# Sharing the softmax row-sum additions of the attention pass between GpSimd and VectorE

A Trainium2 kernel in raw Bass, reviewed for correctness before it was run.

## The reference

~~~python
import numpy as np
import jax
import jax.numpy as jnp
def _softmax(x, axis=-1):
    return jax.nn.softmax(x, axis=axis)
def _gelu(x):
    return jax.nn.gelu(x, approximate=True)
def _silu(x):
    return jax.nn.silu(x)
def _sigmoid(x):
    return jax.nn.sigmoid(x)
def _layernorm(x, axis=-1, eps=1e-05):
    m = jnp.mean(x, axis=axis, keepdims=True)
    v = jnp.var(x, axis=axis, keepdims=True)
    return (x - m) / jnp.sqrt(v + eps)
def _scatter_add(tgt, idx, src, axis=0):
    return tgt.at[idx].add(src)
def _segment_sum(src, seg, n):
    return jax.ops.segment_sum(src, seg, n)
kernel_name = 'mk_seq_preln_d1_jaxref_r2_c3366b'
def setup_inputs(seed: int=0):
    np.random.seed(seed)
    _w = jnp.asarray
    def _L0_attn_setup():
        import jax, jax.numpy as jnp
        import numpy as np
        RSQRT2 = 2 ** (-0.5)
        B, S, D_IN = (2, 2048, 512)
        H, D_HEAD = (8, 64)
        QK_DIM = H * D_HEAD
        V_DIM = H * D_HEAD
        OUT_DIM = D_IN
        LN_EPS = 1e-05
        def _layernorm(y, gamma, beta):
            mu = jnp.mean(y, axis=-1, keepdims=True)
            var = jnp.mean(jnp.square(y - mu), axis=-1, keepdims=True)
            return (y - mu) * jax.lax.rsqrt(var + LN_EPS) * gamma + beta
        key = jax.random.key(seed)
        ks = jax.random.split(key, 8)
        def lecun(k, fan_in, shape):
            return jax.random.normal(k, shape, dtype=jnp.float32) * (1.0 / np.sqrt(fan_in))
        return {'x': jax.random.normal(ks[0], (B, S, D_IN), dtype=jnp.float32), 'W_qk': lecun(ks[1], D_IN, (D_IN, 2 * QK_DIM)), 'b_qk': jnp.zeros((2 * QK_DIM,), jnp.float32), 'W_v': lecun(ks[2], D_IN, (D_IN, V_DIM)), 'b_v': jnp.zeros((V_DIM,), jnp.float32), 'W_out': lecun(ks[3], V_DIM, (V_DIM, OUT_DIM)), 'b_out': jnp.zeros((OUT_DIM,), jnp.float32), 'ln_gamma': jnp.ones((OUT_DIM,), jnp.float32), 'ln_beta': jnp.zeros((OUT_DIM,), jnp.float32)}
    _L0_attn_in = _L0_attn_setup()
    def _L0_ffn_setup():
        import jax, jax.numpy as jnp
        import numpy as np
        DIM = 512
        def _reference_tuple_inner(x, W_r, W_k, W_v, mu_r, mu_k):
            B, T, C = x.shape
            x_prev = jnp.concatenate([jnp.zeros((B, 1, C), x.dtype), x[:, :-1, :]], axis=1)
            xr = mu_r * x + (1.0 - mu_r) * x_prev
            xk = mu_k * x + (1.0 - mu_k) * x_prev
            r = jax.nn.sigmoid(jnp.einsum('btc,dc->btd', xr, W_r))
            k = jnp.einsum('btc,dc->btd', xk, W_k)
            k_act = jnp.square(jax.nn.relu(k))
            out = r * jnp.einsum('btc,dc->btd', k_act, W_v)
            new_state = x[:, -1, :]
            return (out, new_state)
        key = jax.random.key(seed)
        ks = jax.random.split(key, 6)
        B, T, C = (8, 1024, DIM)
        x = jax.random.normal(ks[0], (B, T, C), dtype=jnp.float32)
        s = 1.0 / np.sqrt(C)
        W_r = jax.random.uniform(ks[1], (C, C), jnp.float32, -s, s)
        W_k = jax.random.uniform(ks[2], (C, C), jnp.float32, -s, s)
        W_v = jax.random.uniform(ks[3], (C, C), jnp.float32, -s, s)
        mu_r = jax.random.uniform(ks[4], (C,), jnp.float32)
        mu_k = jax.random.uniform(ks[5], (C,), jnp.float32)
        return {'x': x, 'W_r': W_r, 'W_k': W_k, 'W_v': W_v, 'mu_r': mu_r, 'mu_k': mu_k}
    _L0_ffn_in = _L0_ffn_setup()
    _d = {'L0_attn_x': _L0_attn_in['x'], 'L0_attn_W_qk': _L0_attn_in['W_qk'], 'L0_attn_b_qk': _L0_attn_in['b_qk'], 'L0_attn_W_v': _L0_attn_in['W_v'], 'L0_attn_b_v': _L0_attn_in['b_v'], 'L0_attn_W_out': _L0_attn_in['W_out'], 'L0_attn_b_out': _L0_attn_in['b_out'], 'L0_attn_ln_gamma': _L0_attn_in['ln_gamma'], 'L0_attn_ln_beta': _L0_attn_in['ln_beta'], 'L0_ffn_W_r': _L0_ffn_in['W_r'], 'L0_ffn_W_k': _L0_ffn_in['W_k'], 'L0_ffn_W_v': _L0_ffn_in['W_v'], 'L0_ffn_mu_r': _L0_ffn_in['mu_r'], 'L0_ffn_mu_k': _L0_ffn_in['mu_k']}
    _x0 = _d['L0_attn_x']
    _d['L0_attn_x'] = jax.random.normal(jax.random.fold_in(jax.random.key(seed), 1), (8, 1024, 512), dtype=_x0.dtype)
    del _x0
    return _d
def reference(L0_attn_x, L0_attn_W_qk, L0_attn_b_qk, L0_attn_W_v, L0_attn_b_v, L0_attn_W_out, L0_attn_b_out, L0_attn_ln_gamma, L0_attn_ln_beta, L0_ffn_W_r, L0_ffn_W_k, L0_ffn_W_v, L0_ffn_mu_r, L0_ffn_mu_k):
    def _L0_attn_ref(x, W_qk, b_qk, W_v, b_v, W_out, b_out, ln_gamma, ln_beta):
        import jax, jax.numpy as jnp
        import numpy as np
        RSQRT2 = 2 ** (-0.5)
        B, S, D_IN = (2, 2048, 512)
        H, D_HEAD = (8, 64)
        QK_DIM = H * D_HEAD
        V_DIM = H * D_HEAD
        OUT_DIM = D_IN
        LN_EPS = 1e-05
        def _layernorm(y, gamma, beta):
            mu = jnp.mean(y, axis=-1, keepdims=True)
            var = jnp.mean(jnp.square(y - mu), axis=-1, keepdims=True)
            return (y - mu) * jax.lax.rsqrt(var + LN_EPS) * gamma + beta
        b, s, _ = x.shape
        scale = D_HEAD ** (-0.5)
        qk = x @ W_qk + b_qk
        qk = qk.reshape(b, s, H, D_HEAD, 2)
        q, k = (qk[..., 0], qk[..., 1])
        v = (x @ W_v + b_v).reshape(b, s, H, D_HEAD)
        sim = jnp.einsum('bihd,bjhd->bhij', q, k) * scale
        attn = jax.nn.softmax(sim, axis=-1)
        o = jnp.einsum('bhij,bjhd->bihd', attn, v)
        o = o.reshape(b, s, V_DIM)
        y = _layernorm(o @ W_out + b_out, ln_gamma, ln_beta)
        return (y + x) * RSQRT2
    def _L0_ffn_ref(x, W_r, W_k, W_v, mu_r, mu_k):
        import jax, jax.numpy as jnp
        import numpy as np
        DIM = 512
        def _reference_tuple_inner(x, W_r, W_k, W_v, mu_r, mu_k):
            B, T, C = x.shape
            x_prev = jnp.concatenate([jnp.zeros((B, 1, C), x.dtype), x[:, :-1, :]], axis=1)
            xr = mu_r * x + (1.0 - mu_r) * x_prev
            xk = mu_k * x + (1.0 - mu_k) * x_prev
            r = jax.nn.sigmoid(jnp.einsum('btc,dc->btd', xr, W_r))
            k = jnp.einsum('btc,dc->btd', xk, W_k)
            k_act = jnp.square(jax.nn.relu(k))
            out = r * jnp.einsum('btc,dc->btd', k_act, W_v)
            new_state = x[:, -1, :]
            return (out, new_state)
        return _reference_tuple_inner(x, W_r, W_k, W_v, mu_r, mu_k)[0]
    x = L0_attn_x
    x = x + _L0_attn_ref(_layernorm(x, axis=-1), L0_attn_W_qk, L0_attn_b_qk, L0_attn_W_v, L0_attn_b_v, L0_attn_W_out, L0_attn_b_out, L0_attn_ln_gamma, L0_attn_ln_beta)
    x = x + _L0_ffn_ref(_layernorm(x, axis=-1), L0_ffn_W_r, L0_ffn_W_k, L0_ffn_W_v, L0_ffn_mu_r, L0_ffn_mu_k)
    return x
_drawn_inputs = setup_inputs
def setup_inputs(seed=0):
    import zlib
    import numpy as np
    out = dict(_drawn_inputs(seed))
    spreads = {'L0_attn_b_qk': (0.0, 0.493),
     'L0_attn_b_v': (0.0, 0.1),
     'L0_attn_b_out': (0.0, 0.1),
     'L0_attn_ln_gamma': (1.0, 0.2),
     'L0_attn_ln_beta': (0.0, 0.1)}
    factors = {'L0_ffn_W_r': 5.355, 'L0_ffn_mu_r': 8.0}
    for name, (base, spread) in spreads.items():
        noise = np.random.default_rng([zlib.crc32(name.encode()), seed]).standard_normal(out[name].shape)
        drawn = base * np.exp(spread * noise) if base else spread * noise
        out[name] = jnp.asarray(drawn.astype(out[name].dtype))
    for name, factor in factors.items():
        out[name] = (out[name] * factor).astype(out[name].dtype)
    return out
~~~

## The kernel before

This version passed the check below.

Parts that the change does not touch are left out, as marked.

~~~python
from contextlib import ExitStack
import concourse.bass as bass
from concourse import mybir
F32 = mybir.dt.float32
F32R = mybir.dt.float32r
ALU = mybir.AluOpType
ACT = mybir.ActivationFunctionType
AX_X = mybir.AxisListType.X
P = 128
B, T, C = 8, 1024, 512
HEADS, DH = 8, 64
KC = C // P
TT = T // P
HALF = T // 2
V_ROWS = [1, 4, 7, 10]
XHATS = 4
EPS = 1e-5
RSQRT2 = 2.0 ** -0.5
SCALE = DH ** -0.5
def f32(ap):
    return ap.bitcast(F32)
def chunks_of(o_scratch):
# ... lines 23 to 27 left out
def attention_pass(nc, x, w_qk, b_qk, w_v, b_v, w_out, w_r, spare, stage, o_hi_scratch, o_lo_scratch, inv_scratch, ln1_stats,
                   ident):
    with ExitStack() as ctx:
        def sb(name, shape, dt=F32):
            return ctx.enter_context(nc.sbuf_tensor(name, shape, dt))
        def sem(name):
            return ctx.enter_context(nc.semaphore(name))
# ... lines 35 to 46 left out
        v = sb("v", [P, TT, C])
        probs = sb("probs", [P, TT, T])
        acc = sb("acc", [P, T])
        half_max = sb("half_max", [P, TT, 2])
        neg_max = sb("neg_max", [P, TT])
# ... lines 52 to 67 left out
        shift = sb("shift", [P, TT])
        raw_area = probs[:, :, :].rearrange("p a b -> p (a b)")
        wqk_raw = raw_area[:, 0:KC * 2 * C].rearrange("p (k h d s) -> p k h d s", k=KC, h=HEADS, s=2)
        wv_raw = raw_area[:, KC * 2 * C:KC * 3 * C].rearrange("p (k n) -> p k n", k=KC)
        ps_st = [ctx.enter_context(nc.psum_tensor(f"ps_st{i}", [P, T], F32)) for i in range(2)]
        ps_max = [ctx.enter_context(nc.psum_tensor(f"ps_max{i}", [P, HALF], F32)) for i in range(2)]
        ps_o = ctx.enter_context(nc.psum_tensor("ps_o", [P, HALF], F32))
        ps_misc = ctx.enter_context(nc.psum_tensor("ps_misc", [P, HALF], F32))
# ... lines 76 to 123 left out
        scores_done = sem("scores_done")
        exp_done = sem("exp_done")
        acc_done = sem("acc_done")
        sum_done = sem("sum_done")
        pv_done = sem("pv_done")
        sum_copied = sem("sum_copied")
# ... lines 130 to 143 left out
        def turn_bank(t):
            bank = ps_misc if t in (4, 5, 6) else ps_max[1] if t in (1, 3) else ps_max[0]
            return bank[:, :].rearrange("p (k n) -> p k n", k=KC)
        def has_next(b, h, ahead, last):
            return not (last and h + ahead >= HEADS)
        with nc.Block() as block:
# ... lines 150 to 171 left out
                    sp.dma_start(f32(qB[h % 2][DH:DH + 1, :]).rearrange("o (r n) -> o r n", r=TT),
                                 f32(max_row[:, :])).then_inc(max_row_in, 16)
                def square_sums(b, h):
                    sp.wait_ge(sum_copied, 8 * b + h + 1)
                    for half in range(2):
                        sp.dma_start(sums_sq[16 * half:16 * half + 16, :],
                                     sums[DH * half:DH * half + 1, :].rearrange("o (r n) -> o r n", r=16)).then_inc(sums_in, 16)
                def spread_inv(b, h):
                    sp.wait_ge(recip_done, 8 * b + h + 1)
                    sp.dma_start(inv_scratch[h % 2].rearrange("a (r n) -> (a r) n", r=16), inv_sq[:, :]).then_inc(inv_out, 16)
                    sp.wait_ge(inv_out, 128 * b + 16 * h + 16)
                    for half in range(2):
                        sp.dma_start(inv_cols[DH * half:DH * half + DH, :],
                                     inv_scratch[h % 2][half:half + 1, :].broadcast_to([DH, HALF])).then_inc(inv_in, 16)
                def store_o(b, h):
                    sp.wait_ge(oT_lo_done, 8 * b + h + 1)
                    for half in range(2):
                        dims = slice(half * DH, (half + 1) * DH)
                        sp.dma_start(o_hi_scratch[b][half, h, :, :], oT_hi[h % 2][dims, :]).then_inc(oT_free[h % 2], 16)
                        sp.dma_start(o_lo_scratch[b][half, h, :, :], oT[h % 2][dims, :]).then_inc(oT_free[h % 2], 16)
                def head(b, h, last):
                    if h == 2 and not last:
                        sp.wait_ge(xhat_done, 8 * b + 8)
                        for i in range(4):
                            load_x(b + 1, i)
                    if h == 5 and last:
                        sp.wait_ge(xhat_done, 8 * B)
                        sp.dma_start(stage[:, 0], w_out.rearrange("(k p) n -> p k n", p=P)).then_inc(pass2_in, 16)
                        sp.dma_start(stage[:, 1], w_r.rearrange("(k p) n -> p k n", p=P)).then_inc(pass2_in, 16)
                    if has_next(b, h, 1, last):
                        copy_qk(b, h + 1, 0)
                    place_max_row(b, h)
                    if h >= 1:
                        square_sums(b, h - 1)
                    if h >= 2:
                        store_o(b, h - 2)
                    if has_next(b, h, 1, last):
                        copy_qk(b, h + 1, 1)
                    if h >= 1:
                        spread_inv(b, h - 1)
                copy_qk(0, 0, 0)
                copy_qk(0, 0, 1)
                head(0, 0, False)
                head(0, 1, False)
                for b in range(B - 1):
                    for h in range(2, HEADS + 2):
                        head(b, h, False)
                for h in range(2, HEADS):
                    head(B - 1, h, True)
                store_o(B - 1, HEADS - 2)
                store_o(B - 1, HEADS - 1)
                sp.wait_ge(pass2_in, 32)
                for i in range(2):
                    sp.wait_ge(oT_free[i], 16 + 256 * B)
            @block.gpsimd
            def _(pool):
                pool.memset(ident[:, :], 0.0).then_inc(ident_set, 1)
                pool.wait_ge(ident_set, 1)
                pool.affine_select(out=ident[:, :], in_=ident[:, :], compare_op=ALU.not_equal, fill=1.0, base=0,
                                   pattern=[[-1, P]], channel_multiplier=1).then_inc(ident_set, 1)
                pool.memset(neg_half[:, :], -0.5).then_inc(half_set, 1)
                pool.memset(eps[:, :], EPS).then_inc(half_set, 1)
                pool.memset(neg_one[:, :], -1.0).then_inc(half_set, 1)
                pool.wait_ge(half_set, 3)
                def rstd_of(b):
                    pool.wait_ge(bn_done, b)
                    pool.tensor_tensor(rstd[:, :], mean_var[:, :, 1], eps[:, :], ALU.add).then_inc(eps_done, 1)
                    pool.wait_ge(eps_done, b)
                    pool.tensor_tensor(shift[:, :], mean_var[:, :, 0], neg_one[:, :], ALU.mult).then_inc(shift_step, 1)
                    pool.tensor_tensor(rstd[:, :], rstd[:, :], neg_half[:, :], ALU.pow).then_inc(rstd_step, 1)
                    pool.wait_ge(shift_step, b)
                    pool.wait_ge(rstd_step, b)
                    pool.tensor_tensor(shift[:, :], shift[:, :], rstd[:, :], ALU.mult).then_inc(rstd_done, 1)
                def first_rstd_of(i):
                    pair = slice(2 * i, 2 * i + 2)
                    pool.wait_ge(first_bn, i + 1)
                    pool.tensor_tensor(rstd[:, pair], mean_var[:, pair, 1], eps[:, pair], ALU.add).then_inc(first_eps, 1)
                    pool.wait_ge(first_eps, i + 1)
                    pool.tensor_tensor(rstd[:, pair], rstd[:, pair], neg_half[:, pair], ALU.pow).then_inc(first_scaled, 1)
                def add_probs(b, h, j):
                    if j == 1:
                        if h >= 1:
                            pool.wait_ge(sum_done, 8 * b + h)
                        pool.wait_ge(exp_done, 64 * b + 8 * h + 2)
                        pool.tensor_tensor(acc[:, :], probs[:, 0, :], probs[:, 1, :], ALU.add).then_inc(acc_done, 1)
                    else:
                        pool.wait_ge(exp_done, 64 * b + 8 * h + j + 1)
                        pool.wait_ge(acc_done, 56 * b + 7 * h + j - 1)
                        pool.tensor_tensor(acc[:, :], acc[:, :], probs[:, j, :], ALU.add).then_inc(acc_done, 1)
                def normalise_o(b, h):
                    pool.wait_ge(o_copied, 8 * b + h + 1)
                    pool.wait_ge(inv_in, 256 * b + 32 * h + 32)
                    pool.tensor_tensor(oT[h % 2][:, :], oT[h % 2][:, :], inv_cols[:, :], ALU.mult).then_inc(o_done, 1)
                def split_o(b, h):
                    pool.wait_ge(oT_hi_done, 8 * b + h + 1)
                    pool.tensor_tensor(oT[h % 2][:, :].bitcast(F32R), oT[h % 2][:, :], oT_hi[h % 2], ALU.subtract).then_inc(oT_lo_done, 1)
                for i in range(TT // 2):
                    first_rstd_of(i)
                for kc in range(KC):
                    pool.wait_ge(wk_hi_done, kc + 1)
                    pool.tensor_tensor(wqk_lo[:, kc, :, 1, :], wqk_raw[:, kc, :, :, 1], f32(wqk_hi[:, kc, :, 1, :]),
                                       ALU.subtract).then_inc(wk_lo_done, 1)
                pool.wait_ge(wv_hi_done, 1)
                pool.tensor_tensor(wv_lo[:, :, :], wv_raw, f32(wv_hi[:, :, :]), ALU.subtract).then_inc(wv_lo_done, 1)
                def head(b, h, last):
                    if h >= 2:
                        normalise_o(b, h - 2)
                        split_o(b, h - 2)
                    if h == 5 and not last:
                        rstd_of(b + 1)
                    for j in range(1, TT):
                        add_probs(b, h, j)
                head(0, 0, False)
                head(0, 1, False)
                for b in range(B - 1):
                    for h in range(2, HEADS + 2):
                        head(b, h, False)
                for h in range(2, HEADS):
                    head(B - 1, h, True)
                normalise_o(B - 1, HEADS - 2)
                split_o(B - 1, HEADS - 2)
                split_o(B - 1, HEADS - 1)
            @block.vector
            def _(dve):
                dve.memset(ones[:, :], 1.0).then_inc(ones_set, 1)
                for i in range(2):
                    dve.memset(f32(kB[i][DH:DH + 1, :]), 1.0).then_inc(ones_set, 1)
                    dve.memset(oT[i][:, :], 0.0).then_inc(oT_free[i], 16)
                def stats(b, t):
                    dve.wait_ge(x_in[t // 2], 16 * b + 16)
                    dve.bn_stats(bn6[:, t, :], xb[:, t, :]).then_inc(bn_step, 1)
                def aggregate():
                    for t in range(TT):
                        ins = dve.bn_aggr(mean_var[:, t, :], bn6[:, t, :])
                    ins.then_inc(bn_done, 1)
                def keep_stats(b):
                    dve.tensor_copy(ln1_stats[:, slice(b * TT, b * TT + TT), 0], mean_var[:, :, 0])
                    dve.tensor_copy(ln1_stats[:, slice(b * TT, b * TT + TT), 1], rstd[:, :]).then_inc(stats_kept, 1)
                def normalise(b, t):
                    if t >= XHATS:
                        dve.wait_ge(xhatT_done, 8 * b + t - XHATS + 1)
                    dve.tensor_scalar(xhat[t % XHATS][:, :], xb[:, t, :], mean_var[:, t, 0:1], rstd[:, t:t + 1],
                                      ALU.subtract, ALU.mult).then_inc(xhat_done, 1)
                def store_xT_lo(b, t, turned):
                    dve.wait_ge(xT_hi_done, 8 * b + t + 1)
                    cols = slice(t * P, (t + 1) * P)
                    dve.tensor_tensor(xT_lo[:, :, cols], turned, f32(xT_hi[:, :, cols]),
                                      ALU.subtract).then_inc(xT_lo_done, 1)
                def store_qk_lo(b, h, half, ps=ps_misc):
                    dve.wait_ge(qk_hi_done, 16 * b + 2 * h + half + 1)
                    cols = slice(half * HALF, (half + 1) * HALF)
                    i, hd = h % 2, h % HEADS
                    dve.scalar_tensor_tensor(kA[i][0:DH, cols], ps[DH:P, :], bqk[DH:P, hd:hd + 1],
                                             f32(kA[i][DH:P, cols]), ALU.add, ALU.subtract).then_inc(k_lo_done, 1)
                    dve.scalar_tensor_tensor(qB[i][0:DH, cols], ps[0:DH, :], bqk[0:DH, hd:hd + 1],
                                             f32(qA[i][0:DH, cols]), ALU.add, ALU.subtract).then_inc(q_lo_done, 1)
                def store_v(b, t):
                    dve.wait_ge(v_done, 8 * b + t + 1)
                    dve.tensor_tensor(v[:, t, :], v_bank(b, t), bv[:, :], ALU.add).then_inc(v_stored, 1)
                def reduce_max(b, h, first, end):
                    for j in range(first, end):
                        r, kh = rows_of(j)
                        dve.wait_ge(rows_done, 128 * b + 16 * h + j + 1)
                        dve.tensor_reduce(half_max[:, r, kh:kh + 1], ps_max[(j + 1) % 2][:, :], AX_X,
                                          ALU.max).then_inc(max_done, 1)
                def join_max(b, h):
                    dve.wait_ge(max_done, 128 * b + 16 * h + 16)
                    dve.tensor_reduce(neg_max[:, :], half_max[:, :, :], AX_X, ALU.max, negate=True).then_inc(neg_max_done, 1)
                def invert_sums(b, h):
                    dve.wait_ge(sums_in, 256 * b + 32 * h + 32)
                    dve.reciprocal(inv_sq[:, :], sums_sq[:, :]).then_inc(recip_done, 1)
                for i in range(TT // 2):
                    for t in (2 * i, 2 * i + 1):
                        stats(0, t)
                    dve.wait_ge(bn_step, 2 * i + 2)
                    for t in (2 * i, 2 * i + 1):
                        ins = dve.bn_aggr(mean_var[:, t, :], bn6[:, t, :])
                    ins.then_inc(first_bn, 1)
                    if i >= 1:
                        for t in (2 * i - 2, 2 * i - 1):
                            dve.wait_ge(first_scaled, i)
                            normalise(0, t)
                    if i >= 2:
                        for t in (2 * i - 4, 2 * i - 3):
                            store_xT_lo(0, t, first_turns[t % 4])
                dve.wait_ge(first_scaled, TT // 2)
                for t in (TT - 2, TT - 1):
                    normalise(0, t)
                for t in range(TT - 4, TT):
                    store_xT_lo(0, t, first_turns[t % 4])
                for kc in range(KC):
                    dve.wait_ge(wq_hi_done, kc + 1)
                    dve.scalar_tensor_tensor(wqk_lo[:, kc, :, 0, :], wqk_raw[:, kc, :, :, 0], SCALE,
                                             f32(wqk_hi[:, kc, :, 0, :]), ALU.mult, ALU.subtract).then_inc(wq_lo_done, 1)
                dve.wait_ge(b_in, 48)
                dve.tensor_scalar(bqk[0:DH, :], bqk[0:DH, :], SCALE, None, ALU.mult).then_inc(bqk_done, 1)
                keep_stats(0)
                for half in range(2):
                    store_qk_lo(0, 0, half, (ps_misc, ps_o)[half])
                for t in range(4):
                    reduce_max(0, 0, 3 * t, 3 * t + 3)
                    store_v(0, t)
                reduce_max(0, 0, 12, 16)
                join_max(0, 0)
                def plain_head(b, h, last):
                    place = h % HEADS
                    extra = not last
                    if extra and place == 5:
                        dve.wait_ge(bn_step, 8 * b + 16)
                    store_qk_lo(b, h + 1, 0)
                    if extra and 2 <= place <= 4:
                        for t in range(3 * place - 6, min(3 * place - 3, TT)):
                            stats(b + 1, t)
                    if extra and place == 5:
                        aggregate()
                    reduce_max(b, h + 1, 0, 3)
                    store_qk_lo(b, h + 1, 1)
                    reduce_max(b, h + 1, 3, 4)
                    if h >= 1:
                        invert_sums(b, h - 1)
                    reduce_max(b, h + 1, 4, 16)
                    join_max(b, h + 1)
                def late_v_head(b, h):
                    bb = b + h // HEADS
                    store_qk_lo(b, h + 1, 0)
                    reduce_max(b, h + 1, 0, 3)
                    store_qk_lo(b, h + 1, 1)
                    reduce_max(b, h + 1, 3, 4)
                    if h >= 1:
                        invert_sums(b, h - 1)
                    reduce_max(b, h + 1, 4, 7)
                    store_v(bb, 4)
                    reduce_max(b, h + 1, 7, 9)
                    store_v(bb, 5)
                    reduce_max(b, h + 1, 9, 10)
                    store_v(bb, 6)
                    reduce_max(b, h + 1, 10, 12)
                    store_v(bb, 7)
                    reduce_max(b, h + 1, 12, 16)
                    join_max(b, h + 1)
                def turning_head(b, h):
                    store_qk_lo(b, h + 1, 0)
                    for t in range(2):
                        store_xT_lo(b + 1, t, turn_bank(t))
                    store_qk_lo(b, h + 1, 1)
                    for t in range(2, 4):
                        store_xT_lo(b + 1, t, turn_bank(t))
                    reduce_max(b, h + 1, 0, 2)
                    store_xT_lo(b + 1, 4, turn_bank(4))
                    reduce_max(b, h + 1, 2, 4)
                    invert_sums(b, h - 1)
                    reduce_max(b, h + 1, 4, 5)
                    store_xT_lo(b + 1, 5, turn_bank(5))
                    reduce_max(b, h + 1, 5, 7)
                    reduce_max(b, h + 1, 7, 16)
                    join_max(b, h + 1)
                def early_v_head(b, h):
                    store_qk_lo(b, h + 1, 0)
                    for t in range(6, 8):
                        store_xT_lo(b + 1, t, turn_bank(t))
                    reduce_max(b, h + 1, 0, 3)
                    invert_sums(b, h - 1)
                    store_qk_lo(b, h + 1, 1)
                    reduce_max(b, h + 1, 3, 7)
                    store_v(b + 1, 0)
                    reduce_max(b, h + 1, 7, 9)
                    store_v(b + 1, 1)
                    reduce_max(b, h + 1, 9, 11)
                    store_v(b + 1, 2)
                    reduce_max(b, h + 1, 11, 13)
                    store_v(b + 1, 3)
                    reduce_max(b, h + 1, 13, 16)
                    join_max(b, h + 1)
                def head(b, h, last):
                    place = h % HEADS
                    if place == 0:
                        late_v_head(b, h)
                    elif place == 6 and not last:
                        turning_head(b, h)
                    elif place == 7 and not last:
                        early_v_head(b, h)
                    elif place == 7:
                        invert_sums(b, h - 1)
                    else:
                        plain_head(b, h, last)
                head(0, 0, False)
                head(0, 1, False)
                for b in range(B - 1):
                    for h in range(2, HEADS + 2):
                        head(b, h, False)
                for h in range(2, HEADS):
                    head(B - 1, h, True)
                dve.wait_ge(sum_done, 8 * B)
                dve.reciprocal(xhat[0][:, :], ps_max[1][:, :]).then_inc(recip_done, 1)
                dve.wait_ge(recip_done, 8 * B)
                dve.wait_ge(oT_free[1], 16 + 256 * B - 64)
                dve.tensor_tensor(oT[1][:, :], ps_o[:, :], xhat[0][:, :], ALU.mult).then_inc(o_last, 1)
            @block.scalar
            def _(act):
                def split_wqk(kc):
                    act.wait_ge(wqk_in[kc], 16)
                    act.activation(wqk_hi[:, kc, :, 1, :], wqk_raw[:, kc, :, :, 1], ACT.Copy).then_inc(wk_hi_done, 1)
                    act.activation(wqk_hi[:, kc, :, 0, :], wqk_raw[:, kc, :, :, 0], ACT.Copy,
                                   scale=SCALE).then_inc(wq_hi_done, 1)
                def keep_stats(b):
                    act.wait_ge(rstd_done, b)
                    act.activation(ln1_stats[:, slice(b * TT, b * TT + TT), 0], mean_var[:, :, 0], ACT.Copy)
                    act.activation(ln1_stats[:, slice(b * TT, b * TT + TT), 1], rstd[:, :], ACT.Copy).then_inc(stats_kept, 1)
                def normalise(b, t):
                    if t >= XHATS:
                        act.wait_ge(xhatT_done, 8 * b + t - XHATS + 1)
                    act.activation(xhat[t % XHATS][:, :], xb[:, t, :], ACT.Identity, scale=rstd[:, t:t + 1],
                                   bias=shift[:, t:t + 1]).then_inc(xhat_done, 1)
                def store_xT_hi(b, t, turned):
                    act.wait_ge(xhatT_done, 8 * b + t + 1)
                    act.activation(xT_hi[:, :, t * P:(t + 1) * P], turned, ACT.Copy).then_inc(xT_hi_done, 1)
                def store_qk_hi(b, h, half, ps=ps_misc):
                    act.wait_ge(qk_done, 16 * b + 2 * h + half + 1)
                    cols = slice(half * HALF, (half + 1) * HALF)
                    i, hd = h % 2, h % HEADS
                    act.activation(kA[i][DH:P, cols], ps[DH:P, :], ACT.Identity, bias=bqk[DH:P, hd:hd + 1])
                    act.activation(qA[i][0:DH, cols], ps[0:DH, :], ACT.Identity,
                                   bias=bqk[0:DH, hd:hd + 1]).then_inc(qk_hi_done, 1)
                def store_max_row(b, h):
                    act.wait_ge(max_turned, 8 * b + h + 1)
                    act.activation(max_row[:, :], ps_max[0][0:TT, 0:P], ACT.Copy).then_inc(max_row_done, 1)
                def store_sums(b, h):
                    act.wait_ge(sum_done, 8 * b + h + 1)
                    if h >= 1:
                        act.wait_ge(o_done, 8 * b + h)
                    act.activation(sums[:, :], ps_max[1][:, :], ACT.Copy).then_inc(sum_copied, 1)
# ... lines 503 to 506 left out
                def store_o_hi(b, h, done=o_done):
                    act.wait_ge(done, 1 if done is o_last else 8 * b + h + 1)
                    act.activation(oT_hi[h % 2].bitcast(F32R), oT[h % 2][:, :], ACT.Copy).then_inc(oT_hi_done, 1)
                def exponent(b, h, first, end):
                    for j in range(first, end):
                        act.wait_ge(scores_done, 64 * b + 8 * h + j + 1)
                        if h >= 1:
                            act.wait_ge(acc_done, 56 * b + 7 * h - 7 + max(j, 1))
                        act.activation(probs[:, j, :], ps_st[j % 2][:, :], ACT.Exp).then_inc(exp_done, 1)
                for kc in range(KC):
                    for t in (2 * kc, 2 * kc + 1):
# ... lines 518 to 589 left out
                def head(b, h, last):
# ... lines 591 to 595 left out
                    elif place == 7 and not last:
                        early_v_head(b, h)
                    else:
                        plain_head(b, h, not (last and place == 7))
                head(0, 0, False)
# ... lines 601 to 609 left out
            def _(pe):
# ... lines 611 to 659 left out
                def scores(b, h, first, end):
                    for j in range(first, end):
# ... lines 662 to 666 left out
                        if h >= 1 or j >= 2:
                            pe.wait_ge(exp_done, 64 * b + 8 * h + j - 1)
                        tile = slice(j * P, (j + 1) * P)
                        for half in range(2):
# ... lines 671 to 674 left out
                def p_at_v(b, h, first_tile):
# ... lines 676 to 678 left out
                    for j in range(first_tile, first_tile + 4):
                        pe.wait_ge(exp_done, 64 * b + 8 * h + j + 1)
                        for half in range(2):
                            ins = pe.matmul(ps_o[half * DH:(half + 1) * DH, :], v[:, j, hd * DH:(hd + 1) * DH],
                                            probs[:, j, half * HALF:(half + 1) * HALF], start=(j == 0), stop=(j == TT - 1))
                    if first_tile == 4:
                        ins.then_inc(pv_done, 1)
                def sum_rows(b, h, all_max):
                    pe.wait_ge(neg_max_done, all_max)
                    pe.wait_ge(acc_done, 56 * b + 7 * h + 7)
                    for half in range(2):
                        ins = pe.matmul(ps_max[1][half * DH:(half + 1) * DH, :], ones[:, :],
                                        acc[:, half * HALF:(half + 1) * HALF], start=True, stop=True)
                    ins.then_inc(sum_done, 1)
                pe.wait_ge(ident_set, 2)
                for t in range(TT):
# ... lines 695 to 881 left out
                def head(b, h, last):
# ... lines 883 to 889 left out
                    elif place == 7:
                        final_head(b, h)
                    else:
                        plain_head(b, h, last)
                head(0, 0, False)
# ... lines 895 to 900 left out
def mix_pass(nc, x, o_hi_scratch, o_lo_scratch, spare, stage, b_out, gamma, beta, w_k, w_v, mu_r, mu_k, out, ln1_stats, ident):
    with ExitStack() as ctx:
        def sb(name, shape, dt=F32):
            return ctx.enter_context(nc.sbuf_tensor(name, shape, dt))
        def sem(name):
            return ctx.enter_context(nc.semaphore(name))
        CHUNK = T // 2
        NT = CHUNK // P
        CHUNKS = B * 2
        NAMES = ("out", "r", "k", "v")
# ... lines 911 to 941 left out
        bank = [ctx.enter_context(nc.psum_tensor(f"bank{i}", [P, C], F32)) for i in range(8)]
        ps_y, ps_k, ps_r, ps_v = bank[0:2], bank[2:4], bank[4:6], bank[6:8]
        ps_turn = ps_y + ps_r
        WEIGHT_TURNS = [(0, 2), (2, 4), (4, 6), (6, 12)]
# ... lines 946 to 985 left out
        rkv_done = sem("rkv_done")
        sum_done = sem("sum_done")
        out_done = sem("out_done")
        o_hi_view = chunks_of(o_hi_scratch)
# ... lines 990 to 1001 left out
        with nc.Block() as block:
            @block.sync
            def _(sp):
# ... lines 1005 to 1020 left out
                def step(g, par, first, second):
# ... lines 1022 to 1026 left out
                    if second:
                        for t in range(NT):
                            sp.wait_ge(sum_done, 4 * g - 3 + t)
                            sp.dma_start(out_view[g - 1][:, t, :], gate[:, t, :]).then_inc(out_done, 16)
                over_steps(sp, step)
                sp.wait_ge(out_done, 16 * NT * CHUNKS + 16)
            @block.gpsimd
            def _(pool):
# ... lines 1035 to 1038 left out
                def step(g, par, first, second):
                    if first:
                        pool.wait_ge(bn_y, g + 1)
                        pool.tensor_tensor(rstd_y[:, :], mv_y[:, :, 1], eps[:, :], ALU.add).then_inc(eps_step, 1)
                        pool.wait_ge(eps_step, 2 * g + 3)
                        pool.tensor_tensor(rstd_y[:, :], rstd_y[:, :], neg_half[:, :], ALU.pow).then_inc(rstd_y_done, 1)
                        for t in range(NT):
                            pool.wait_ge(res_act, 4 * g + t + 1)
                            pool.tensor_tensor(xc[:, t, :], xc[:, t, :], bet[:, :], ALU.add).then_inc(res_done, 1)
                        pool.wait_ge(bn_2, g + 1)
                        pool.tensor_tensor(rstd_2[:, :], mv_2[:, :, 1], eps[:, :], ALU.add).then_inc(eps_step, 1)
                        pool.wait_ge(eps_step, 2 * g + 4)
                        pool.tensor_tensor(rstd_2[:, :], rstd_2[:, :], neg_half[:, :], ALU.pow).then_inc(rstd_2_done, 1)
                    if second:
                        for t in range(NT):
                            pool.wait_ge(rkv_done, 4 * g - 3 + t)
                            pool.tensor_tensor(gate[:, t, :], gate[:, t, :], x2[1 - par][:, t, :],
                                               ALU.add).then_inc(sum_done, 1)
                over_steps(pool, step)
            @block.vector
            def _(dve):
# ... lines 1060 to 1064 left out
                def residual_scales(g):
# ... lines 1066 to 1071 left out
                    dve.wait_ge(xs_step, 3 * g + 3)
                    dve.tensor_scalar(xs[:, :, 0], xs[:, :, 0], 1.0, None, ALU.add).then_inc(xs_done, 1)
                def store_y(g, t):
                    dve.wait_ge(y_done, 4 * g + t + 1)
                    dve.tensor_tensor(y[:, t, :], ps_y[t % 2][:, :], bo[:, :], ALU.add).then_inc(y_stored, 1)
                    dve.wait_ge(y_stored, 4 * g + t + 1)
                    dve.bn_stats(bn6[:, t, :], y[:, t, :]).then_inc(bn_step, 1)
# ... lines 1079 to 1082 left out
                def residual(g, par, t):
# ... lines 1084 to 1087 left out
                    dve.scalar_tensor_tensor(x2[par][:, t, :], y[:, t, :], rstd_y[:, t:t + 1], xc[:, t, :], ALU.mult,
                                             ALU.add).then_inc(x2_done, 1)
                    dve.wait_ge(x2_done, 4 * g + t + 1)
                    dve.bn_stats(bn6[:, t, :], x2[par][:, t, :]).then_inc(bn2_step, 1)
# ... lines 1092 to 1099 left out
                def mix(g, n):
                    for kc in range(KC):
                        dve.wait_ge(before_done[n], 4 * g + kc + 1)
                        dve.scalar_tensor_tensor(mixed[:, kc, :], lnT[:, kc, 1:CHUNK + 1], mu[n][:, kc:kc + 1],
                                                 mixed[:, kc, :], ALU.mult, ALU.add).then_inc(mixed_done[n], 1)
                def mix_lo(g, n):
                    for kc in range(KC):
# ... lines 1107 to 1116 left out
                for n in "kr":
                    dve.tensor_scalar(mu1[n][:, :], mu[n][:, :], -1.0, 1.0, ALU.mult, ALU.add).then_inc(small_set, 1)
                dve.memset(lnT[:, :, 0:1], 0.0).then_inc(out_done, 16)
                def step(g, par, first, second):
# ... lines 1121 to 1156 left out
                    if first:
                        aggregate(mv_2, bn_2)
                        if par == 1:
                            dve.tensor_copy(lnT[:, :, 0:1], lnT[:, :, CHUNK:CHUNK + 1]).then_inc(prev_done, 1)
                        else:
                            dve.memset(lnT[:, :, 0:1], 0.0).then_inc(prev_done, 1)
                        dve.wait_ge(rstd_2_done, g + 1)
# ... lines 1164 to 1242 left out
            def _(pe):
# ... lines 1244 to 1263 left out
                def step(g, par, first, second):
# ... lines 1265 to 1293 left out
                    if first:
                        for t in range(NT):
# ... lines 1296 to 1298 left out
                            elif second:
                                pe.wait_ge(gate_done, 4 * f + t + 1)
                            else:
                                pe.wait_ge(w_lo_done, 10)
                            for k in range(KC):
# ... lines 1304 to 1311 left out
def seq_preln_block(nc, x, w_qk, b_qk, w_v, b_v, w_out, b_out, gamma, beta, w_r, w_k, w_v2, mu_r, mu_k, out):
    with ExitStack() as ctx:
        ident = ctx.enter_context(nc.sbuf_tensor("ident", [P, P], F32))
        ln1_stats = ctx.enter_context(nc.sbuf_tensor("ln1_stats", [P, B * TT, 2], F32))
        stage = ctx.enter_context(nc.sbuf_tensor("stage", [P, 2, KC, C], F32))
        spare = ctx.enter_context(nc.sbuf_tensor("spare", [P, KC, C], F32))
        o_hi_scratch = nc.dram_tensor("o_hi_scratch", [B, 2, HEADS, DH, HALF], F32, kind="Internal").ap()
        o_lo_scratch = nc.dram_tensor("o_lo_scratch", [B, 2, HEADS, DH, HALF], F32, kind="Internal").ap()
        inv_scratch = nc.dram_tensor("inv_scratch", [2, 2, HALF], F32, kind="Internal").ap()
# ... lines 1321 to 1323 left out
_INS = ["L0_attn_x", "L0_attn_W_qk", "L0_attn_b_qk", "L0_attn_W_v", "L0_attn_b_v", "L0_attn_W_out", "L0_attn_b_out",
        "L0_attn_ln_gamma", "L0_attn_ln_beta", "L0_ffn_W_r", "L0_ffn_W_k", "L0_ffn_W_v", "L0_ffn_mu_r", "L0_ffn_mu_k"]
def kernel(**inputs):
# ... lines 1327 to 1332 left out
    for name in _INS:
        a = _np.ascontiguousarray(inputs[name])
        arrays[f"in_{name}_dram"] = a
        args.append(nc.dram_tensor(f"in_{name}_dram", a.shape, _mybir.dt.from_np(a.dtype), kind="ExternalInput").ap())
    args.append(nc.dram_tensor("out_dram", [B, T, C], F32, kind="ExternalOutput").ap())
# ... lines 1338 to 1341 left out
~~~

## The change

GpSimd adds the eight probability tiles of each head into `acc` in seven steps, and that chain is long. The change hands the first step, `acc = probs[0] + probs[1]`, to VectorE in the plain heads, and GpSimd then starts its chain at tile 2. The new `add_first_probs` keeps the same waits on `sum_done` and `exp_done` and the same increment of `acc_done`, so every other engine's counts stay as they were. It sits after the fifth row-maximum reduction, where its inputs should already be available.

~~~diff
--- before.py
+++ after.py
@@ -278,9 +278,10 @@
                         normalise_o(b, h - 2)
                         split_o(b, h - 2)
                     if h == 5 and not last:
                         rstd_of(b + 1)
-                    for j in range(1, TT):
+                    first = 2 if 1 <= h % HEADS <= 5 else 1
+                    for j in range(first, TT):
                         add_probs(b, h, j)
                 head(0, 0, False)
                 head(0, 1, False)
                 for b in range(B - 1):
@@ -372,8 +373,13 @@
                     reduce_max(0, 0, 3 * t, 3 * t + 3)
                     store_v(0, t)
                 reduce_max(0, 0, 12, 16)
                 join_max(0, 0)
+                def add_first_probs(b, h):
+                    if h >= 1:
+                        dve.wait_ge(sum_done, 8 * b + h)
+                    dve.wait_ge(exp_done, 64 * b + 8 * h + 2)
+                    dve.tensor_tensor(acc[:, :], probs[:, 0, :], probs[:, 1, :], ALU.add).then_inc(acc_done, 1)
                 def plain_head(b, h, last):
                     place = h % HEADS
                     extra = not last
                     if extra and place == 5:
@@ -388,9 +394,11 @@
                     store_qk_lo(b, h + 1, 1)
                     reduce_max(b, h + 1, 3, 4)
                     if h >= 1:
                         invert_sums(b, h - 1)
-                    reduce_max(b, h + 1, 4, 16)
+                    reduce_max(b, h + 1, 4, 5)
+                    add_first_probs(b, h)
+                    reduce_max(b, h + 1, 5, 16)
                     join_max(b, h + 1)
                 def late_v_head(b, h):
                     bb = b + h // HEADS
                     store_qk_lo(b, h + 1, 0)
~~~

## The check

The check is the build for the chip, then a run in the instruction-level simulator with its race detector on. The run must end, and the outputs must be finite and agree with the reference within bounds. The ways it can end:

A. it passes
B. a data race: two accesses to the same memory (SBUF, PSUM or DRAM) that nothing orders, a PSUM bank conflict among them
C. a semaphore race: a wait that different increments can meet, or an increment or clear that is not ordered with a wait and can change what the wait sees
D. deadlock or hang: instructions wait on each other for ever, whether the build finds the cycle, the simulator stops, or the run times out
E. NaN or inf turns up in an output or on the way
F. wrong values: finite, but they differ from the reference by more than the check allows
G. a read of memory that was never written or still holds another tile's data, or an access out of bounds
H. the build refuses the kernel: no space, an operand or instruction that the hardware rules do not allow, or a check of the builder such as low-precision accumulation
I. the chip stops the program with an error

## The review, before the run

The riskiest point is whether both engines agree on which heads moved. The two sides decide it differently. GpSimd uses a formula, `first = 2 if 1 <= h % HEADS <= 5 else 1`. VectorE adds wherever `plain_head` is called.

VectorE dispatch, place by place:
- Place 0 goes to `late_v_head`, which has no add. GpSimd starts at 1, so they agree.
- Places 1 to 5 go to `plain_head`, which adds. GpSimd starts at 2, so they agree. This includes `h = 9` (place 1), where `8 * b + h` still counts correctly.
- Place 6 goes to `turning_head` only under `place == 6 and not last`. In the last batch it falls through to `plain_head(b, h, last)`.
- Place 7 goes to `early_v_head` or to a bare `invert_sums`. Neither adds, and GpSimd starts at 1.

So `b = 7, h = 6, last = True` does not match. `head(B - 1, h, True)` on VectorE reaches `plain_head`, hence `add_first_probs(7, 6)`. On GpSimd `1 <= 6 <= 5` is false, so `first = 1` and `add_probs(7, 6, 1)` runs as well.

Both instructions wait for `sum_done >= 62` and `exp_done >= 498`, and both write all of `acc`. Neither waits for the other. GpSimd's step j=1 has no wait on `acc_done`, and VectorE never waits on it. The two writes of `acc` are therefore unordered. VectorE's write is also unordered with GpSimd's later in-place steps j=2 and j=3, so it can erase tiles already added.

`acc_done` also goes wrong. It stands at 434 before this head and should gain 7; it gains 8. GpSimd's wait for 435 at j=2 can be met by either increment. The `sum_rows` wait for 441 can be met after j=6. This is a semaphore race too, but each add touches `acc` before its own completion increment, so the memory conflict should be seen first.

Other places checked:
- **`acc` in the agreeing heads, safe.** GpSimd's last add leads to PE's wait on `acc_done` (56b + 7h), then `sum_done` 8b + h, then VectorE's add. GpSimd's j=2 waits for `acc_done` 56b + 7h + 1. The increments from the two engines are totally ordered.
- **`probs[:, 0]` and `probs[:, 1]`, safe.** VectorE reads them after `exp_done` 64b + 8h + 2. ACT overwrites both in the next head only after `acc_done >= 56b + 7(h+1) - 7 + max(j, 1)`, which for j=0 and j=1 is VectorE's increment.
- **`sum_done` wait, no new blocking.** `invert_sums(b, h - 1)` just before it already depends on that sum through `sum_copied` and `sums_in`.
- **Deadlock on `exp_done`, not fully closed.** VectorE now stops after `reduce_max(b, h + 1, 4, 5)` until two exponents of head h exist. With two alternating `ps_max` banks PE can still issue rows 5 and 6. Scores 0 and 1 must therefore precede row 7 in PE's program. PE's schedule is not shown, but eight scores against sixteen rows makes this likely.
- **Shapes and dtypes, safe.** All operands are fp32 [128, 1024] in SBUF starting at partition 0. Both SBUF inputs share a quadrant, so the Trainium skill's VectorE page gives no hang condition here.
- **Numerics.** The same fp32 addition runs on another engine, so the agreeing heads do not change materially.
- **Uninitialised reads.** In every head j=1 still writes `acc` before j=2 reads it.

The place that deserves the least trust is the last batch's head 6, where the fallback to `plain_head` disagrees with GpSimd's range. The ranges would agree if GpSimd's condition included `last and place == 6`, or if VectorE's add were limited to places 1 to 5.

Chances: A 3%, B 63%, C 23%, D 6%, E 0%, F 3%, G 1%, H 1%, I 0%.

Forecast: B.

## The result

The version failed with a data race.

~~~text
RaceCondition: Single-core race (core 0)
WRITE(acc) without proper synchronization with prior op WRITE(acc) which is Pool instruction #568, but this WRITE is only synchronized with Pool instructions through #566.
Prior Instruction I-3022 :  PL TensorTensor wait:S[exp_done]>=498 out=[dt.float32@acc_set:[[1024, 128], [1, 1024]]] in=[dt.float32@probs_set:[[8192, 128], [1, 1024]], dt.float32@probs_set+1024:[[8192, 128], [1, 1024]]] op=AluOpType.add  update:S[acc_done]++1
Current Instruction I-6353 : DVE TensorTensor wait:S[exp_done]>=498 out=[dt.float32@acc_set:[[1024, 128], [1, 1024]]] in=[dt.float32@probs_set:[[8192, 128], [1, 1024]], dt.float32@probs_set+1024:[[8192, 128], [1, 1024]]] op=AluOpType.add  update:S[acc_done]++1
~~~

## The repair

A later version passed the same check. Against the failing version:

~~~diff
--- before.py
+++ after.py
@@ -390,19 +390,20 @@
                             stats(b + 1, t)
                     if extra and place == 5:
                         aggregate()
                     reduce_max(b, h + 1, 0, 3)
                     store_qk_lo(b, h + 1, 1)
                     reduce_max(b, h + 1, 3, 4)
                     if h >= 1:
                         invert_sums(b, h - 1)
                     reduce_max(b, h + 1, 4, 5)
-                    add_first_probs(b, h)
+                    if 1 <= place <= 5:
+                        add_first_probs(b, h)
                     reduce_max(b, h + 1, 5, 16)
                     join_max(b, h + 1)
                 def late_v_head(b, h):
                     bb = b + h // HEADS
                     store_qk_lo(b, h + 1, 0)
                     reduce_max(b, h + 1, 0, 3)
                     store_qk_lo(b, h + 1, 1)
                     reduce_max(b, h + 1, 3, 4)
                     if h >= 1:
~~~

## Why

The fault is a disagreement about which heads moved. GpSimd decides by place: `first = 2 if 1 <= h % HEADS <= 5 else 1`. VectorE decides by function: it adds wherever `plain_head` runs, through the unconditional `add_first_probs(b, h)`.

VectorE's dispatch sends places 1 to 5 to `plain_head` in every batch, 40 heads in all. There the two rules agree. Place 6 leaves `plain_head` only under `elif place == 6 and not last:`. In the last batch that test fails, `place == 7` fails too, and the final `else` calls `plain_head(7, 6, True)`. On GpSimd the same head has `6 % 8 = 6`, outside the range, so `first` is 1 and `add_probs(7, 6, 1)` also runs. Head 6 of batch 7 therefore gets its first addition twice.

The message fits that head and no other. Both instructions carry `wait:S[exp_done]>=498`. The value is 64b + 8h + 2, so 8b + h = 62. With h at most 9 this means b = 7, h = 6. Both instructions write the whole of `acc`, `[[1024, 128], [1, 1024]]`, from tiles 0 and 1 of `probs`.

Nothing orders the two writes. Each engine waits for `sum_done` 62 and `exp_done` 498, and those waits put both adds after the previous head's row sum and after this head's first two exponents, but neither after the other. GpSimd's step j=1 does not wait on `acc_done`, and VectorE does not wait on `acc_done` at all.

The gap between #566 and #568 also fits. VectorE's `invert_sums(7, 5)` waits for `sums_in`. That follows `sum_copied` 62, and `store_sums(7, 5)` on ScalarE waited for `o_done` 61, which is GpSimd's `normalise_o(7, 4)`. GpSimd next issues the subtract of `split_o(7, 4)` and then the add. If #566 is the normalising multiply, the add is two instructions later, #568. The absolute numbering of the checker is not shown, so this part is consistent rather than proved.

The count goes wrong in the same head. `acc_done` enters at 434 and gains eight instead of seven. GpSimd's wait for 435 at j=2 can be met by either engine. The run stopped at the memory race, so whether the semaphore checker would also have objected is not run. Whether the final values would have been wrong is also not run.

The repair puts `if 1 <= place <= 5:` in front of `add_first_probs(b, h)`. This is the same range as GpSimd's formula. It removes VectorE's add in one head only, (7, 6), where GpSimd does all seven steps as before the change. The second writer disappears and the count returns to seven, so this is a cure and not a silenced check. The shown hunk makes no other change. The `reduce_max` calls before and after it are unchanged, so the place of the add and the split of the reductions had nothing to do with the failure.

Extending GpSimd's range to cover place 6 of the last batch should also make the two rules agree, but that is not run.

## On a chip

It could do harm on a chip: the overview page of the Trainium skill says the engines run in parallel and that unsynchronised access to the same memory is a real hazard. By the code, a VectorE add that lands after GpSimd's step j=2 or j=3 resets `acc` to the first two tiles, which makes the row sum too small and the normalised head too large. If both adds finish before j=2 starts, they write the same sum, but the extra increment still lets the `sum_rows` wait for 441 be met after j=6, so the row sum can miss the last tile; no run on a chip is shown.

## The review in hindsight

The review named the head, the two rules and the letter. The step that decided it was walking the dispatch place by place on both engines with `last` set, and noticing that "In the last batch it falls through to `plain_head(b, h, last)`". It then put numbers on the collision, and its `exp_done >= 498` is the value in the tool's message.

It also weighed the semaphore race in the same head and gave a reason for ranking it second: each add touches `acc` before its own increment. The run reported the memory race, as that reasoning predicted.

The doubt it left about a deadlock on `exp_done` rested on PE's schedule, which is left out above. The repaired version keeps the add at the same point in 40 heads and passes, which closes that doubt.

## What to carry to other kernels

When a step moves from one engine to another, list the trips in which the old engine skips it and the trips in which the new engine runs it, and compare the two lists, first and last batch included. A condition on the trip index and a call inside a shared function are two different rules; a dispatcher's final `else` can admit a trip that the index range excludes. Check also that the semaphore gains the same count in every trip, since a doubled step shows up there as one increment too many.
